# A change to a kernel

A Trainium2 kernel in raw Bass. Each change is traced through the code before it is run; then its result is given, and at the end why.

## The inputs

From the reference program:

~~~python
kernel_name = 'mk_recurrent_d1_jaxref_r4_da2846'
_drawn_inputs = setup_inputs
def setup_inputs(seed: int=0):
    np.random.seed(seed)
    _w = jnp.asarray
    def _L0_attn_setup():
        import jax, jax.numpy as jnp
        import numpy as np
        D_IN = 512
        D_OUT = 512
        NUM_HEADS = 16
        HEAD_DIM = D_OUT // NUM_HEADS
        BLOCK_SIZE = 512
        BATCH = 4
        key = jax.random.key(seed)
        k_x, k_q, k_k, k_v, k_o = jax.random.split(key, 5)
        scale = 1.0 / np.sqrt(D_IN)
        return {'x': jax.random.normal(k_x, (BATCH, BLOCK_SIZE, D_IN), dtype=jnp.float32), 'Wq': jax.random.normal(k_q, (D_OUT, D_IN), dtype=jnp.float32) * scale, 'Wk': jax.random.normal(k_k, (D_OUT, D_IN), dtype=jnp.float32) * scale, 'Wv': jax.random.normal(k_v, (D_OUT, D_IN), dtype=jnp.float32) * scale, 'Wo': jax.random.normal(k_o, (D_OUT, D_OUT), dtype=jnp.float32) * scale}
    _L0_attn_in = _L0_attn_setup()
    def _L0_ffn_setup():
        import jax, jax.numpy as jnp
        import numpy as np
        B, S, D, H = (4, 512, 512, 2048)
        def fwht(x):
            orig_shape = x.shape
            n = orig_shape[-1]
            x = x.reshape(-1, n)
            h = 1
            while h < n:
                xb = x.reshape(-1, n // (2 * h), 2, h)
                a = xb[:, :, 0, :]
                b = xb[:, :, 1, :]
                x = jnp.stack([a + b, a - b], axis=2).reshape(-1, n)
                h *= 2
            scale = jnp.asarray(1.0 / np.sqrt(n), dtype=x.dtype)
            return (x * scale).reshape(orig_shape)
        key = jax.random.key(seed)
        kx, k1, k2, k3 = jax.random.split(key, 4)
        x = jax.random.normal(kx, (B, S, D), dtype=jnp.float32)
        W1 = jax.random.normal(k1, (H, D), dtype=jnp.float32) * (1.0 / np.sqrt(D))
        W2 = jax.random.normal(k2, (D, H), dtype=jnp.float32) * (1.0 / np.sqrt(H))
        W3 = jax.random.normal(k3, (H, D), dtype=jnp.float32) * (1.0 / np.sqrt(D))
        return {'x': x, 'W1': W1, 'W2': W2, 'W3': W3}
    _L0_ffn_in = _L0_ffn_setup()
    _d = {'L0_attn_x': _L0_attn_in['x'], 'L0_attn_Wq': _L0_attn_in['Wq'], 'L0_attn_Wk': _L0_attn_in['Wk'], 'L0_attn_Wv': _L0_attn_in['Wv'], 'L0_attn_Wo': _L0_attn_in['Wo'], 'L0_ffn_W1': _L0_ffn_in['W1'], 'L0_ffn_W2': _L0_ffn_in['W2'], 'L0_ffn_W3': _L0_ffn_in['W3']}
    _x0 = _d['L0_attn_x']
    _d['L0_attn_x'] = jax.random.normal(jax.random.fold_in(jax.random.key(seed), 1), (2, 1024, 512), dtype=_x0.dtype)
    del _x0
    return _d
def setup_inputs(seed=0):
    import zlib
    import numpy as np
    out = dict(_drawn_inputs(seed))
    spreads = {}
    factors = {}
    for name, (base, spread) in spreads.items():
        noise = np.random.default_rng([zlib.crc32(name.encode()), seed]).standard_normal(out[name].shape)
        drawn = base * np.exp(spread * noise) if base else spread * noise
        out[name] = jnp.asarray(drawn.astype(out[name].dtype))
    for name, factor in factors.items():
        out[name] = (out[name] * factor).astype(out[name].dtype)
    return out
~~~

## The kernel

This version passes the check below. Parts that the changes do not touch are left out, as marked.

~~~python
import concourse.bass as bass
from concourse import mybir
from contextlib import ExitStack
import itertools
F32 = mybir.dt.float32
F32R = mybir.dt.float32r
F16 = mybir.dt.float16
BF16 = mybir.dt.bfloat16
ALU = mybir.AluOpType
ACT = mybir.ActivationFunctionType
AX = mybir.AxisListType
P = 128
B, S, D = 2, 1024, 512
HID = 2048
NH, DH = 16, 32
KT = D // P
JT = HID // P
NT = S // P
W = 512
NC = S // W
# ... lines 21 to 26 stand in the diff
VN = 2 * DH + 1
STACK = 3 * DH
STACK_LOADS = 3 * 16
QK_STORES = 2 * 16
STEPS = [(c, k) for c in range(NC) for k in range(TPC * (c + 1))]
NS = len(STEPS)
MAX_ORDER = [7, 0, 5, 1, 6, 2, 4, 3]
NE = 4
SLOTS = NH * NS
# ... lines 36 to 40 left out
MT_AT = 7
NARROW_LAST = (3,)
V_TOP = 1024.0
# ... lines 44 to 50 stand in the diff
WV_AT = {9: (0, 1), 10: (2, 3)}
MAX_BEFORE = {1: [0], 2: [1, 2], 3: [3, 4], 4: [5, 6], 5: [7]}
MT_BEFORE = 7
NB = 4
GROUPS = 4
LAST_SLAB_AT = 4
GMM = 3 * KT
# ... lines 58 to 63 stand in the diff
NORM_AT = [(1, 0), (2, 0)]
FFN_ALL = NH * GROUPS * GMM
def ffn_upto(g):
    even, last = SLOTS - NS, SLOTS + 2
    if g < even:
        return FFN_PRE + (g + 1) // NS * GROUPS * GMM + sum(FFN_SHARE[:(g + 1) % NS])
    done = FFN_PRE + even * GROUPS * GMM // NS
    return min(FFN_ALL, done + (FFN_ALL - done) * (g + 1 - even) // (last + 1 - even))
def ffn_slot(i):
    return next(g for g in range(-1, SLOTS + DRAIN) if ffn_upto(g) > i)
def build(nc, x, wq, wk, wv, wo, w1w3, w2, hadamard, out):
    qk_parts = nc.dram_tensor("qk_parts", [4, D, S], F32R, kind="Internal").ap()
# ... lines 76 to 78 left out
    with ctx:
        def sb(name, shape, dt, stack=ctx):
            return stack.enter_context(nc.sbuf_tensor(name, shape, dt))
        def bank(name, banks=1):
            return ctx.enter_context(nc.psum_tensor(name, [P, banks, W], F32))
        def sem(name):
            return ctx.enter_context(nc.semaphore(name))
        ident = sb("ident", [P, P], F32)
        had_r = sb("had_r", [P, P], F32R)
        v_scale = sb("v_scale", [P, D], F32)
        v_unscale = sb("v_unscale", [P, KT], F32)
        causal = sb("causal", [P, S], BF16)
        with ExitStack() as r:
            wv_raw = sb("wv_raw", [P, KT, D], F32, r)
            wht_mid = sb("wht_mid", [P, JT, P], F32, r)
        ctx_nat = sb("ctx_nat", [P, NT, D], F32)
        w13 = sb("w13", [P, 2, D], F32)
        stage = [sb(f"stage{i}", [P, D], F32) for i in range(3)]
# ... lines 97 to 102 stand in the diff
        w_lo = [sb(f"w{m}_lo", [P, KT, D], F32R) for m in range(3)]
        wht_in = [sb(f"wht_in{i}", [P, JT, P], F32) for i in range(2)]
        with ExitStack() as r:
            xb = sb("xb", [P, NT, D], F32, r)
        with ExitStack() as r:
            qk_st = [sb(f"qk_st{i}", [P, 2, S], F32R, r) for i in (1, 2)]
# ... lines 109 to 133 stand in the diff
        q_st = [t[:, 0, :] for t in qk_st]
        k_st = [t[:, 1, :] for t in qk_st]
        g_hi, g_lo = [sb("g_hi0", [P, JT // 2, D], F32R)], [sb("g_lo0", [P, JT // 2, D], F32R)]
        ct_hi = [sb(f"ct_hi{i}", [P, KT, P], F32R) for i in range(2)]
        ct_lo = [sb(f"ct_lo{i}", [P, KT, P], F32R) for i in range(2)]
        g_hi.append(sb("g_hi1", [P, JT // 2, D], F32R))
        g_lo.append(sb("g_lo1", [P, JT // 2, D], F32R))
        h_hi = [sb(f"h_hi{i}", [P, JT // 2, P], F32R) for i in range(2)]
        h_lo = [sb(f"h_lo{i}", [P, JT // 2, P], F32R) for i in (1, 0)][::-1]
        x_in = [sb(f"x_in{i}", [P, D], F32) for i in range(2)]
        y = [sb(f"y{i}", [P, D], F32) for i in range(2)]
        F = [bank("f0"), bank("f1")]
        SB = [bank("s0"), bank("s1")]
        M = bank("m", 2)
        X = bank("xs")
        O = bank("o")
        const_ready = sem("const_ready")
        had_in = sem("had_in")
        phase_done = sem("phase_done")
        x_loaded = [sem(f"x_loaded{i}") for i in range(len(X_PARTS))]
        weight_in = [sem(f"weight_in{i}") for i in range(5)]
        w2_in = [sem(f"w2_in{i}") for i in range(5)]
        split_hi, split_lo = sem("split_hi"), sem("split_lo")
        stats_done, mv_done, var_done, sqrt_done, newton = (
            sem(n) for n in ("stats_done", "mv_done", "var_done", "sqrt_done", "newton"))
        xn_done, xt_ps, xt_hi_done, xt_lo_done = (
            sem(n) for n in ("xn_done", "xt_ps", "xt_hi_done", "xt_lo_done"))
        proj_ps, proj_hi_done, proj_lo_done = (sem(n) for n in ("proj_ps", "proj_hi_done", "proj_lo_done"))
        wv_in, wv_abs, bound_ps, v_scale_step, unscale_ps, unscale_done = (
            sem(n) for n in ("wv_in", "wv_abs", "bound_ps", "v_scale_step", "unscale_ps", "unscale_done"))
        wv_scaled, wv_hi_done, wv_lo_done = sem("wv_scaled"), sem("wv_hi_done"), sem("wv_lo_done")
        wo_in, wo_hi_done, wo_lo_done = sem("wo_in"), sem("wo_hi_done"), sem("wo_lo_done")
# ... lines 166 to 172 stand in the diff
        scores_ps, exp_done, mask_done, p_hi_done, p_lo_done, pv_done = (
            sem(n) for n in ("scores_ps", "exp_done", "mask_done", "p_hi_done", "p_lo_done", "pv_done"))
# ... lines 175 to 180 stand in the diff
        ct_ps, ct_hi_done, ct_lo_done, attn_ps, attn_done = (
            sem(n) for n in ("ct_ps", "ct_hi_done", "ct_lo_done", "attn_ps", "attn_done"))
        w2_hi, w2_lo = ([v[:].rearrange("p k c -> p (k c)")[:, i * D:(i + 1) * D] for i in range(2)]
                        for v in (h_hi[1], h_lo[1]))
        had_ready, w2_hi_done, w2_lo_done = sem("had_ready"), sem("w2_hi_done"), sem("w2_lo_done")
        had_ps, g_hi_done, g_lo_done, g_stored = (
            sem(n) for n in ("had_ps", "g_hi_done", "g_lo_done", "g_stored"))
        g_in = [sem(f"g_in{i}") for i in range(2)]
        h_hi_done = [sem(f"h_hi_done{i}") for i in range(2)]
        h_lo_done = [sem(f"h_lo_done{i}") for i in range(2)]
        h_used = [sem(f"h_used{i}") for i in range(2)]
        silu_t, silu_s = sem("silu_t"), sem("silu_s")
        silu_a = [sem(f"silu_a{i}") for i in range(2)]
        x_again = [sem(f"x_again{i}") for i in range(2)]
        y_done = [sem(f"y_done{i}") for i in range(2)]
        y_stored = [sem(f"y_stored{i}") for i in range(2)]
# ... lines 197 to 206 left out
        def after(e, s, count):
            if count > 0:
                e.wait_ge(s, count)
# ... lines 210 to 213 left out
        QK_GROUPS = ([(c, m, o) for c in range(NC - 1) for m in range(2) for o in range(KT)]
# ... lines 215 to 217 left out
        FIRST_HEAD_GROUP = NQK - 2 * KT + 1
        FIRST_STACK = FIRST_HEAD_GROUP + 2
        def group_bank(g):
# ... lines 221 to 226 stand in the diff
        def max_parts(t):
            half = (t + 1) * P // 2
            if t >= TPC:
                return M[:].rearrange("p b w -> p (b w)")[:, W - half:W + half], [(0, half), (half, 2 * half)]
            return X[:, 0, 0:(t + 1) * P], [(0, (t + 1) * P)]
        def ct_bank(t):
            return (X[:, 0, :], M[:, 1, :])[t] if t < 2 else SB[t % 2][:, 0, :]
        def had_bank(a):
            return (X, O)[a % 2][:, 0, :]
        def diagonal(s):
            c, k = STEPS[s]
# ... lines 238 to 248 left out
        def hidden_part(n, c):
            return hidden[:, n % NH:n % NH + 1, c * W:(c + 1) * W]
# ... lines 251 to 257 left out
        CTX_PLAN = {}
        for q in range(0, SLOTS, TPC):
            at = min(q // NS * NS + CTX_AT[q % NS // TPC], SLOTS + 2)
# ... lines 261 to 269 left out
        def _(sp):
# ... lines 271 to 276 left out
            def load_first(b):
                xv = x[b].rearrange("(t p) d -> p t d", p=P)
                def load_part(i):
                    at = slice(*X_PARTS[i])
                    sp.dma_start(xb[:, at, :], xv[:, at, :]).then_inc(x_loaded[i], 16)
# ... lines 282 to 300 left out
            def project(b):
# ... lines 302 to 308 left out
                for g, (c, m, o) in enumerate(QK_GROUPS):
                    sp.wait_ge(proj_lo_done, b * NG + g + 1)
                    for part, src in enumerate((qk_hi, qk_lo)):
                        sp.dma_start(qk_parts[2 * m + part, o * P:(o + 1) * P, c * W:(c + 1) * W].bitcast(F32),
                                     src[g % NB][:].bitcast(F32)).then_inc(qk_stored[g % NB], 16)
# ... lines 314 to 318 left out
                    if g == FIRST_STACK:
                        for i in range(NB):
                            sp.wait_ge(qk_stored[i], (b * (NQK // NB) + (FIRST_HEAD_GROUP - i) // NB + 1) * QK_STORES)
# ... lines 322 to 326 left out
                for i in range(NB):
                    sp.wait_ge(qk_stored[i], (b + 1) * (NQK // NB) * QK_STORES)
                load_w13(b * NH + 1)
                store_maxima(b * NH)
            def load_w13(n):
# ... lines 332 to 335 left out
                sp.dma_start(w13[:], w1w3[n % NH]).then_inc(w13_in, 16)
# ... lines 337 to 341 left out
            def heads(b):
                n0 = b * NH
# ... lines 344 to 356 left out
                sp.wait_ge(w13_lo_done, 4 * (n0 + NH))
# ... lines 358 to 361 left out
                sp.wait_ge(p_lo_done, (n0 + NH) * NS)
                if b == 0:
                    sp.wait_ge(wht_stored, D // P * 16)
# ... lines 365 to 371 left out
            def tail(b):
                if b == 0:
                    for a in range(0, JT, 2):
# ... lines 375 to 378 left out
                        half, at = divmod(a, JT // 2)
# ... lines 380 to 382 left out
                else:
                    sp.wait_ge(g_stored, JT * 16)
# ... lines 385 to 422 left out
        def _(pool):
# ... lines 424 to 431 left out
            def slab_step(s, st, half, part):
# ... lines 433 to 450 left out
                if n > 1:
                    at = (slice(None), slice(part * n // 2, (part + 1) * n // 2))
                    o, a, c = dv[at][:, :, half, :], sv[at][:, :, 0, :], sv[at][:, :, 1, :]
                else:
                    at = slice(part * h * P // 2, (part + 1) * h * P // 2)
                    o, a, c = dv[:, :, half, at], sv[:, :, 0, at], sv[:, :, 1, at]
                pool.tensor_tensor(o, a, c, ALU.subtract if half else ALU.add).then_inc(wht_step, 1)
# ... lines 458 to 462 left out
            def mask(q):
                pool.wait_ge(exp_done, q + 1)
                pool.sem_inc(mask_begun, 1)
                e = expd[q % NE][:, 0:P]
                pool.affine_select(out=e, in_=e, compare_op=ALU.is_ge, fill=0.0, base=0, pattern=[[1, P]],
                                   channel_multiplier=-1).then_inc(mask_done, 1)
# ... lines 469 to 475 stand in the diff
                pool.tensor_tensor(o_sb[c][:, :, 0:DH], o_sb[c][:, :, 0:DH], o_sb[c][:, :, DH:2 * DH], ALU.add
                                   ).then_inc(sum_done, 1)
# ... lines 478 to 480 left out
                pool.tensor_tensor(ctx_nat[:, c * TPC:(c + 1) * TPC, j * DH:(j + 1) * DH], o_sb[c][:, :, 0:DH],
                                   rden[c][:].unsqueeze(2).broadcast_to([P, TPC, DH]), ALU.mult
# ... lines 483 to 487 left out
            def heads(b):
                for j in range(NH):
                    n = b * NH + j
                    for s in range(TPC):
                        mask(n * NS + s)
                    if j > 0:
# ... lines 494 to 500 stand in the diff
                    mask(n * NS + 2 * TPC)
                    combine(n, 0)
                    for s in range(2 * TPC + 1, NS):
# ... lines 504 to 507 left out
                        if b == 0 and 0 <= of < 8 and s >= NS - 2:
                            slab_step(D // P - 1, of // 2, of % 2, s - NS + 2)
                combine(b * NH + NH - 1, 1)
            for b in range(B):
                if b > 0:
                    pool.wait_ge(h_used[1], 1 + b * NT)
# ... lines 514 to 519 stand in the diff
                for piece in range(4):
                    w13_low(b * NH, piece)
                if b == 0:
# ... lines 523 to 526 left out
        def _(act):
            def split_weight(b, i):
                act.wait_ge(weight_in[i % 5], weights_loaded(b, i))
                act.activation(w_hi[i // KT][:, i % KT, :], raw[i % 5], ACT.Copy).then_inc(split_hi, 1)
            def split_wv(b, kt):
                act.wait_ge(wv_scaled, b * KT + kt + 1)
                act.activation(w_hi[2][:, kt, :], wv_raw[:, kt, :], ACT.Copy).then_inc(wv_hi_done, 1)
            def root(b, half):
                c = slice(half * TPC, (half + 1) * TPC)
                act.wait_ge(var_done, 2 * b + half + 1)
                act.activation(std[:, c], var[:, c], ACT.Sqrt).then_inc(sqrt_done, 1)
            def xt(b, t):
                act.wait_ge(xt_ps, b * NT + t + 1)
                if b > 0 and t == 0:
# ... lines 541 to 546 stand in the diff
                    if b > 0 or g >= NB:
                        act.wait_ge(qk_stored[g % NB], (b * NQK + g) // NB * QK_STORES)
                    act.activation(qk_hi[g % NB][:], group_bank(g), ACT.Copy,
                                   scale=SCALE if QK_GROUPS[g][1] == 0 else 1.0).then_inc(proj_hi_done, 1)
# ... lines 551 to 557 left out
                for g in range(NQK):
# ... lines 559 to 563 left out
                        root(b, 1)
                    for t in XT_AFTER.get(g, ()):
                        xt(b, t)
# ... lines 567 to 574 stand in the diff
                for t in range(NT):
                    g = NQK + t
                    act.wait_ge(proj_ps, b * NG + g + 1)
                    act.activation(vparts[:, t, :, 0:DH], group_bank(g).rearrange("p (h d) -> p h d", h=NH),
                                   ACT.Copy).then_inc(proj_hi_done, 1)
                    if t == MT_BEFORE - 1:
                        maxima_hi(b * NH)
            def exp(q):
                c, k = STEPS[q % NS]
                start, need, end = score_cols(c, k)
                act.wait_ge(scores_ps, q + 1)
                after(act, p_lo_done, q - NE + 1)
                act.activation(expd[q % NE][:, 0:end - need], SB[q % 2][:, 0, need - start:end - start],
                               ACT.Exp).then_inc(exp_done, 1)
            def probs_hi(q):
                n, s = divmod(q, NS)
                _, need, end = score_cols(*STEPS[s])
                act.wait_ge(exp_done, q + 1)
                if diagonal(s) is not None:
                    act.wait_ge(mask_done, masks_before(n, s) + 1)
                after(act, pv_done, q - NS + 1)
                act.activation(p_hi[s][:], expd[q % NE][:, 0:end - need], ACT.Copy
                               ).then_inc(p_hi_done, 1)
            def copy_o(n, c):
                act.wait_ge(pv_done, n * NS + (NS if c else TPC))
                after(act, ctx_done, (n - 1) * NC + c + 1)
                act.activation(o_sb[c][:], O[:, 0, 0:TPC * VN].rearrange("p (t v) -> p t v", v=VN), ACT.Copy
                               ).then_inc(o_copied, 1)
            def tanh(n, c):
                act.wait_ge(ffn_ps, n * GROUPS + 2 * c + 1)
                if n == 3 * KT and c == 0:
# ... lines 606 to 616 stand in the diff
                act.activation(m_hi[:], X[0:NT, 0, 0:P], ACT.Copy, scale=-1.0).then_inc(m_hi_done, 1)
            def heads(b):
                n0 = b * NH
                act.preload_act_table(ACT.Exp)
                act.wait_ge(split_lo, split_no(b, NQ))
                for i in range(NB):
                    act.wait_ge(qk_stored[i], (b + 1) * (NQK // NB) * QK_STORES)
                for g in range(SLOTS + DRAIN):
                    j, s = divmod(g, NS)
                    if s == COPY_AT[0] and j < NH:
                        copy_o(n0 + j, 0)
                    if s == COPY_AT[1] and j > 0:
                        copy_o(n0 + j - 1, 1)
                    if g < SLOTS:
                        exp(n0 * NS + g)
                    if 1 <= g <= SLOTS:
                        probs_hi(n0 * NS + g - 1)
# ... lines 634 to 639 stand in the diff
                        maxima_hi(n0 + MT_PLAN[g - 1])
                    if 0 <= g - SLOTS - CT_AT - 1 < 2:
                        ct_high(b, g - SLOTS - CT_AT - 1)
            def ct_high(b, t):
# ... lines 644 to 646 left out
                act.activation(ct_hi[t % 2][:], ct_bank(t).rearrange("p (k c) -> p k c", k=KT),
                               ACT.Copy).then_inc(ct_hi_done, 1)
            def tail(b):
                def hidden_hi(t, halves=(0, 1)):
                    for i in halves:
                        act.wait_ge(h_used[i], 1 + t + b * NT)
                        act.activation(h_hi[i][:], hidden[:, i * (JT // 2):(i + 1) * (JT // 2), bass.ds(t * P, P)],
                                       ACT.Copy).then_inc(h_hi_done[i], 1)
                def w2_high(a):
# ... lines 656 to 658 left out
                    act.activation(w2_hi[a % 2], raw[a % 5], ACT.Copy).then_inc(w2_hi_done, 1)
                def attn_copy(t):
                    act.wait_ge(attn_ps, b * NT + t + 1)
                    act.activation(ctx_nat[:, t, :], M[:, t % 2, :], ACT.Copy).then_inc(attn_done, 1)
# ... lines 663 to 682 left out
                def gate(tp, i):
                    act.wait_ge(h_used[1], 1 + tp * 2 + (i + 1 + b * NT))
                    act.wait_ge(y_stored[i], 1 + (tp + b * NT // 2) * 16)
                    act.activation(y[i][:], F[i][:, 0, :], ACT.Tanh, scale=0.5).then_inc(silu_t, 1)
# ... lines 687 to 709 left out
        def _(dve):
            begin_at_one(dve, *silu_a)
            def split_weight(b, i):
                dve.wait_ge(split_hi, split_no(b, i) + 1)
                hi, lo = w_hi[i // KT], w_lo[i // KT]
                dve.tensor_tensor(lo[:, i % KT, :], raw[i % 5], hi[:, i % KT, :].bitcast(F32),
                                  ALU.subtract).then_inc(split_lo, 1)
            def wv_absolute(kt):
# ... lines 718 to 720 left out
                dve.scalar_tensor_tensor(w_lo[2][:, kt, :], w, -1.0, w, ALU.mult, ALU.max).then_inc(wv_abs, 1)
# ... lines 722 to 735 left out
            def scale_wv(b, kt):
                dve.wait_ge(v_scale_step, 2)
                dve.wait_ge(wv_in, (b + 1) * 16)
                dve.tensor_tensor(wv_raw[:, kt, :], wv_raw[:, kt, :], v_scale[:], ALU.mult).then_inc(wv_scaled, 1)
            def split_wv(b, kt):
                dve.wait_ge(wv_hi_done, b * KT + kt + 1)
                dve.tensor_tensor(w_lo[2][:, kt, :], wv_raw[:, kt, :], w_hi[2][:, kt, :].bitcast(F32),
                                  ALU.subtract).then_inc(wv_lo_done, 1)
# ... lines 744 to 749 left out
            def normalise(b, half):
# ... lines 751 to 760 left out
                dve.scalar_tensor_tensor(tmp[:, c], tmp[:, c], 0.5, var[:, c], ALU.mult, ALU.mult).then_inc(newton, 1)
                dve.wait_ge(newton, 4 * n + 2)
                dve.scalar_tensor_tensor(tmp[:, c], std[:, c], 0.5, tmp[:, c], ALU.mult, ALU.add).then_inc(newton, 1)
# ... lines 764 to 766 left out
                for t in tiles:
                    dve.tensor_scalar(xb[:, t, :], xb[:, t, :], mv[:, t, 0:1], rstd[:, t:t + 1],
                                      ALU.subtract, ALU.mult).then_inc(xn_done, 1)
            def xt(b, t):
                dve.wait_ge(xt_hi_done, b * NT + t + 1)
# ... lines 772 to 777 stand in the diff
                    ps, hi = group_bank(g), qk_hi[g % NB][:].bitcast(F32)
                    dve.scalar_tensor_tensor(qk_lo[g % NB][:], ps, SCALE if QK_GROUPS[g][1] == 0 else 1.0, hi,
                                             ALU.mult, ALU.subtract).then_inc(proj_lo_done, 1)
# ... lines 781 to 788 left out
                for g in range(NQK):
                    qk(g)
                    if g == SPLIT_WK_AFTER:
                        for i in range(KT, 2 * KT):
                            split_weight(b, i)
                    if b == 0 and g == ROOT_AFTER:
# ... lines 795 to 800 stand in the diff
                                wv_absolute(kt)
                        if g == BOUND_AFTER:
# ... lines 803 to 812 left out
                for t in range(NT):
                    heads_of = lambda v: v.rearrange("p (h d) -> p h d", h=NH)
                    for r in MAX_BEFORE.get(t, []):
                        maxima(b * NH, r)
                    g = NQK + t
# ... lines 818 to 825 stand in the diff
                    maxima(b * NH + 1, r)
            def maxima(n, r):
                t = MAX_ORDER[r]
# ... lines 829 to 832 left out
                dve.tensor_tensor_reduce(out=bank, in0=bank,
                                         in1=causal[:, S - width:S], scale=1.0, scalar=LOWEST, op0=ALU.add,
                                         op1=ALU.max, accum_out=mx[n % 2][:, t:t + 1]).then_inc(max_done, 1)
            def maxima_lo(n):
                dve.wait_ge(m_hi_done, n + 1)
                dve.scalar_tensor_tensor(m_lo[:], X[0:NT, 0, 0:P], -1.0, m_hi[:].bitcast(F32), ALU.mult,
                                         ALU.subtract).then_inc(m_lo_done, 1)
            def probs_lo(q):
                s = q % NS
                _, need, end = score_cols(*STEPS[s])
# ... lines 843 to 845 left out
            def split_wo(b, kt):
# ... lines 847 to 852 left out
                dve.scalar_tensor_tensor(wo_lo[:, kt, :], w13[:, kt % 2, :], v_unscale[:, kt:kt + 1],
                                         wo_hi[:, kt, :].bitcast(F32), ALU.mult, ALU.subtract
# ... lines 855 to 858 left out
            def gate(n, c):
                dve.wait_ge(tanh_done, n * NC + c + 1)
                dve.scalar_tensor_tensor(hidden_part(n, c), hidden_part(n, c), 1.0, F[0][:], ALU.add, ALU.mult
                                         ).then_inc(gate_done, 1)
# ... lines 863 to 870 stand in the diff
                    j, s = divmod(g, NS)
                    for jm, r in MAX_PLAN.get(g - 1, []):
                        maxima(n0 + jm, r)
                    if 1 <= g <= SLOTS:
                        probs_lo(n0 * NS + g - 1)
                    if s == COPY_AT[0] and j < NH:
                        denominators(n0 + j, 0)
                    if s == COPY_AT[1] and j > 0:
                        denominators(n0 + j - 1, 1)
                    for jf, c, m in GROUP_PLAN.get(g - 1, []):
                        if m == 0:
# ... lines 882 to 887 stand in the diff
                        maxima_lo(n0 + MT_PLAN[g - 1])
                    if 0 <= g - SLOTS - CT_AT - 1 < 2:
                        ct_low(b, g - SLOTS - CT_AT - 1)
            def ct_low(b, t):
                dve.wait_ge(ct_hi_done, b * NT + t + 1)
                dve.tensor_tensor(ct_lo[t % 2][:], ct_bank(t).rearrange("p (k c) -> p k c", k=KT),
                                  ct_hi[t % 2][:].bitcast(F32), ALU.subtract).then_inc(ct_lo_done, 1)
            def tail(b):
                def hidden_lo(t, halves=(0, 1)):
                    for i in halves:
                        dve.wait_ge(h_hi_done[i], t + (b * NT + 1))
                        dve.tensor_tensor(h_lo[i][:],
                                          hidden[:, i * (JT // 2):(i + 1) * (JT // 2), bass.ds(t * P, P)],
                                          h_hi[i][:].bitcast(F32), ALU.subtract).then_inc(h_lo_done[i], 1)
# ... lines 902 to 907 left out
                if b == 0:
                    dve.wait_ge(hidden_done, NH * NC)
# ... lines 910 to 924 left out
                def finish(tp, i):
# ... lines 926 to 930 left out
                    dve.tensor_tensor(y[i][:].unsqueeze(1), y[i][:].unsqueeze(1), ctx_nat[:, bass.ds(t, 1), :],
                                      ALU.mult).then_inc(silu_s, 1)
# ... lines 933 to 961 left out
        def _(pe):
# ... lines 963 to 965 left out
                pe.matmul(o, a_hi, b_lo, start=False, stop=False)
                return pe.matmul(o, a_lo, b_hi, start=False, stop=last)
# ... lines 968 to 974 stand in the diff
                mm.then_inc(xt_ps, 1)
            def keep_busy(times):
                for _ in range(times):
                    pe.transpose(F[1][:, 0, 0:P], ident[:], ident[:])
            def project(b):
                def first_groups():
                    def products(g, p):
                        r = QK_GROUPS[g][2]
                        w, v = (w_hi, w_hi, w_lo)[p][0], (xt_hi, xt_lo, xt_hi)[p]
# ... lines 984 to 995 left out
                    pe.wait_ge(xt_lo_done, b * NT + TPC)
# ... lines 997 to 1001 left out
                def group(g):
# ... lines 1003 to 1007 left out
                    if g < NQK:
                        c, m, r = QK_GROUPS[g]
                        pe.wait_ge(xt_lo_done, b * NT + (c + 1) * TPC)
# ... lines 1011 to 1029 left out
                for g in range(2, NG):
# ... lines 1031 to 1038 left out
                    for t in XT_AFTER.get(g, ()):
                        transpose_xn(b, t)
                    if b == 0 and g == BOUND_AFTER:
# ... lines 1042 to 1047 stand in the diff
                ffn(b * NH, 0, FFN_PRE)
# ... lines 1049 to 1063 stand in the diff
                    pe.wait_ge(stack_in[n % NH % 3], stacks_loaded(n))
                if r == 1:
# ... lines 1066 to 1071 stand in the diff
                                   start=True, stop=True)
                mm.then_inc(max_ps, 1)
            def transpose_maxima(n):
                pe.wait_ge(max_done, (n + 1) * NT)
                pe.transpose(X[0:NT, 0, 0:P], mx[n % 2][:], ident[:]).then_inc(mt_ps, 1)
            def scores(q):
                n, s = divmod(q, NS)
                c, k = STEPS[s]
                start, _, end = score_cols(c, k)
# ... lines 1081 to 1083 left out
                pe.matmul(SB[q % 2][:, 0, 0:end - start], k_st[n % NH % 3][0:STACK + 2, k * P:(k + 1) * P],
                          q_st[n % NH % 3][0:STACK + 2, start:end], start=True, stop=True).then_inc(scores_ps, 1)
            def context(q):
                n, s = divmod(q, NS)
                c, k = STEPS[s]
                _, need, end = score_cols(c, k)
# ... lines 1090 to 1095 left out
                for t in range(need // P, end // P):
                    at = t * P - need
# ... lines 1098 to 1103 left out
            def ffn(n, first, end):
                for i in range(first, end):
                    g, k = divmod(i, GMM)
                    c, m = divmod(g, 2)
                    kt, p = divmod(k, 3)
                    if i == 0:
                        pe.wait_ge(w13_lo_done, 4 * (n + 1))
                    if g == 1 and k == 0 and n % NH == 0:
                        pe.wait_ge(proj_lo_done, (n // NH + 1) * NG)
# ... lines 1113 to 1119 stand in the diff
            def heads(b):
# ... lines 1121 to 1136 stand in the diff
                        scores(n0 * NS + g)
                    for first, end in CTX_PLAN.get(g, []):
                        for q in range(first, end):
# ... lines 1140 to 1145 stand in the diff
                        pe.wait_ge(m_lo_done, n0 + NH)
                        for t in range(2):
                            transpose_ctx(b, t)
            def transpose_ctx(b, t):
                if t == 2:
                    pe.wait_ge(exp_done, (b + 1) * NH * NS)
# ... lines 1152 to 1159 left out
            def tail(b):
# ... lines 1161 to 1188 left out
                def down(tp, i):
                    t = tp * 2 + i
                    pe.wait_ge(silu_a[i], 1 + tp + b * NT // 2)
                    for h in range(2):
                        pe.wait_ge(h_lo_done[h], t + (b * NT + 1))
                        if b == 0 and t == 0:
                            pe.wait_ge(g_lo_done, (h + 1) * (JT // 2))
# ... lines 1196 to 1202 left out
                pe.wait_ge(hidden_done, (b + 1) * NH * NC)
# ... lines 1204 to 1243 left out
~~~

## The check

Each version is built for the chip and then run in the instruction-level simulator with its race detector on. The run must end, and the outputs must be finite and agree with the reference within bounds. A version can fail by a data race, a semaphore race, a deadlock, NaN or inf, wrong values, a read of memory that it has not written, or a refusal by the build. The simulator fills memory that was never written with NaN and refuses most reads of bytes that still belong to an earlier tile.

## Change 1, to the kernel above

~~~diff
--- before.py
+++ after.py
@@ -21,6 +21,8 @@
 TPC = W // P
 SCALE = float(DH) ** -0.5
 EPS = 1e-5
+ONES_AFTER = [3, 4, 5]
+X_TOP = 2048.0
 W2_SCALE = 0.5 * float(HID) ** -0.5
 MASKED = -1e38
 VC = 66
@@ -44,7 +46,7 @@
 LOWEST = -3e38
 CTX_AT = [7, 10, 15]
 COPY_AT = [8, 4]
-W13_AT = 2
+SUM_AT, SUM_PS_AT, W13_AT = 0, 2, 3
 WO_AT = [1, 2, 7, 9]
 WV_ABS_AFTER = {5: (0, 1), 6: (2, 3)}
 BOUND_AFTER = 8
@@ -58,6 +60,9 @@
 FFN_SHARE = [4, 5, 4, 3, 5, 3, 4, 4, 4, 3, 5, 4]
 X_PARTS = [(0, 1), (1, 2), (2, 3), (3, 4), (4, 6), (6, 8)]
 XT_AFTER = {4: (4,), 5: (5,), 6: (6, 7)}
+X16_AFTER = {2: (0,), 3: (1,), 4: (2, 3), 7: (6, 7), 8: (4,), 9: (5,)}
+X16_ORDER = [t for g in sorted(X16_AFTER) for t in X16_AFTER[g]]
+SUM_AFTER, SUM_PS_AFTER = 2 * KT, 3 * KT + 1
 SPLIT_WK_AFTER, ROOT_AFTER = 1, 2
 BUSY_FIRST, BUSY_LAST = 42, 6
 STATS_AT = [(0, 1), (1, 1)]
@@ -97,6 +102,9 @@
         stats = sb("stats", [P, NT, 6], F32)
         mv = sb("mv", [P, NT, 2], F32)
         var, std, rstd, tmp = (sb(n, [P, NT], F32) for n in ("var", "std", "rstd", "tmp"))
+        w13_ssq = sb("w13_ssq", [P, JT], F32)
+        w13_pow, w13_scale, w13_half, w13_unscale = (
+            sb(n, [P, JT], F32) for n in ("w13_pow", "w13_scale", "w13_half", "w13_unscale"))
         with ExitStack() as r:
             hidden = sb("hidden", [P, JT, S], F32, r)
         w_hi = [sb(f"w{m}_hi", [P, KT, D], F32R) for m in range(3)]
@@ -109,25 +117,32 @@
         wo_hi = sb("wo_hi", [P, KT, D], F32R)
         wo_lo = sb("wo_lo", [P, KT, D], F32R)
         with ExitStack() as r:
-            xt_hi = sb("xt_hi", [P, KT, S], F32R, r)
-            xt_lo = sb("xt_lo", [P, KT, S], F32R, r)
-            w13_hi0 = sb("w13_hi0", [P, 2, D], F32R, r)
-            w13_lo0 = sb("w13_lo0", [P, 2, D], F32R, r)
-            vparts = sb("vparts", [P, NT, NH, VC], F16, r)
+            widths = [min(W, (c + 1) * W - k * P) for c, k in STEPS]
+            with ExitStack() as q:
+                xt_hi = sb("xt_hi", [P, KT, S], F32R, q)
+                xt_lo = sb("xt_lo", [P, KT, S], F32R, q)
+            p_hi = [sb(f"p_hi{s}", [P, widths[s]], F16, r) for s in range(NS)]
+            p_lo = [sb(f"p_lo{s}", [P, widths[s]], F16, r) for s in range(NS)]
+            sb("room_after_p", [P, 4 * KT * S - 2 * sum(widths)], F16, r)
+            w13_hi0 = sb("w13_hi0", [P, 2, D], F16, r)
+            w13_lo0 = sb("w13_lo0", [P, 2, D], F16, r)
             mx = [sb(f"mx{i}", [P, NT], F32, r) for i in range(2)]
             m_hi = sb("m_hi", [NT, P], F32R, r)
             m_lo = sb("m_lo", [NT, P], F32R, r)
+            ones_r = sb("ones_r", [P, P], F32R, r)
+            qk_lo3 = sb("qk_lo3", [P, W], F32R, r)
+            sb("room_before_x", [P, 2 * D - 2 * NT - 3 * P - W], F32, r)
+            x16_hi = sb("x16_hi", [P, KT, S], F16, r)
+            x16_lo = sb("x16_lo", [P, KT, S], F16, r)
+            vparts = sb("vparts", [P, NT, NH, VC], F16, r)
             with ExitStack() as q:
                 qk_hi = [sb(f"qk_hi{i}", [P, W], F32R, q) for i in range(NB)]
-                qk_lo = [sb(f"qk_lo{i}", [P, W], F32R, q) for i in range(NB)]
-                ones_r = sb("ones_r", [P, P], F32R, q)
+                qk_lo = [*(sb(f"qk_lo{i}", [P, W], F32R, q) for i in range(NB - 1)), qk_lo3]
                 had = sb("had", [P, P], F32, q)
-            w13_hi = [w13_hi0, sb("w13_hi1", [P, 2, D], F32R, r)]
-            w13_lo = [w13_lo0, sb("w13_lo1", [P, 2, D], F32R, r)]
+            w13_hi = [w13_hi0, sb("w13_hi1", [P, 2, D], F16, r)]
+            w13_lo = [w13_lo0, sb("w13_lo1", [P, 2, D], F16, r)]
             expd = [*stage, sb("expd3", [P, W], F32, r)]
-            widths = [min(W, (c + 1) * W - k * P) for c, k in STEPS]
-            p_hi = [sb(f"p_hi{s}", [P, widths[s]], F16, r) for s in range(NS)]
-            p_lo = [sb(f"p_lo{s}", [P, widths[s]], F16, r) for s in range(NS)]
+            sb("room_before_o", [P, 13 * P], F32, r)
             o_sb = [sb(f"o_sb{i}", [P, TPC, VN], F32, r) for i in range(NC)]
             rden = [sb(f"rden{i}", [P, TPC], F32, r) for i in range(NC)]
             qk_st.insert(0, sb("qk_st0", [P, 2, S], F32R, r))
@@ -166,7 +181,7 @@
         qk_stored = [sem(f"qk_stored{i}") for i in range(NB)]
         wht_loaded = [sem(f"wht_loaded{i}") for i in range(2)]
         wht_step, wht_stored = sem("wht_step"), sem("wht_stored")
-        ones_ready = sem("ones_ready")
+        ones_ready, ssq_ready = sem("ones_ready"), sem("ssq_ready")
         stack_in = [sem(f"stack_in{i}") for i in range(3)]
         max_ps, max_done, mt_ps, m_hi_done, m_lo_done, m_in = (
             sem(n) for n in ("max_ps", "max_done", "mt_ps", "m_hi_done", "m_lo_done", "m_in"))
@@ -175,6 +190,8 @@
         max_begun, mask_begun = sem("max_begun"), sem("mask_begun")
         o_copied, rden_done, sum_done, ctx_done = (
             sem(n) for n in ("o_copied", "rden_done", "sum_done", "ctx_done"))
+        x16_hi_done, x16_lo_done = sem("x16_hi_done"), sem("x16_lo_done")
+        w13_scaled, w13_sum, w13_sum_ps, w13_scale_step = sem("w13_scaled"), sem("w13_sum"), sem("w13_sum_ps"), sem("w13_scale_step")
         w13_in, w13_hi_done, w13_lo_done = sem("w13_in"), sem("w13_hi_done"), sem("w13_lo_done")
         ffn_ps, tanh_done, gate_done, hidden_done = (
             sem(n) for n in ("ffn_ps", "tanh_done", "gate_done", "hidden_done"))
@@ -221,6 +238,10 @@
             return (F[0], O if g < NQK else SB[0], X if g < NQK else O, F[1])[g % 4][:, 0, :]
         def xt_bank(t):
             return (SB[0][:, 0, :], SB[1][:, 0, :], M[:, 0, :], M[:, 1, :])[t % 4]
+        def w13_sum_bank(n):
+            return M[:, 0, W - 1:W] if n == 0 else X[:, 0, W - 1:W]
+        def x16_no(b, t):
+            return b * NT + X16_ORDER.index(t) + 1
         def score_cols(c, k):
             need, end = max(c * W, k * P), (c + 1) * W
             return min(need, end - 2 * P), need, end
@@ -469,7 +490,11 @@
             def w13_low(n, piece):
                 pool.wait_ge(w13_hi_done, n + 1)
                 at = (slice(None), piece // 2, slice(piece % 2 * (D // 2), (piece % 2 + 1) * (D // 2)))
-                pool.tensor_tensor(w13_lo[n % 2][at], w13[at], w13_hi[n % 2][at].bitcast(F32), ALU.subtract
+                if piece % 2 == 0:
+                    pool.tensor_scalar(w13[:, piece // 2, :], w13[:, piece // 2, :], w13_scale[:, n % NH:n % NH + 1],
+                                       None, ALU.mult).then_inc(w13_scaled, 1)
+                pool.wait_ge(w13_scaled, 2 * n + piece // 2 + 1)
+                pool.tensor_tensor(w13_lo[n % 2][at], w13[at], w13_hi[n % 2][at], ALU.subtract
                                    ).then_inc(w13_lo_done, 1)
             def combine(n, c):
                 pool.wait_ge(o_copied, n * NC + c + 1)
@@ -494,7 +519,7 @@
                         combine(n - 1, 1)
                     if j + 1 < NH:
                         for piece in range(4):
-                            pool.wait_ge(exp_done, n * NS + 4 + piece)
+                            pool.wait_ge(exp_done, n * NS + 5 + piece)
                             w13_low(n + 1, piece)
                     if n < 2:
                         late_steps(1)
@@ -514,6 +539,7 @@
                 pool.memset(vparts[:, :, :, 2 * DH:VN], 1.0).then_inc(ones_ready, 1)
                 if b == 0:
                     pool.memset(ones_r[:].bitcast(F32), 1.0).then_inc(ones_ready, 1)
+                    pool.memset(w13_ssq[:], 0.0).then_inc(ssq_ready, 1)
                     pool.wait_ge(xn_done, NT)
                     transform_slab(0)
                     transform_slab(1)
@@ -541,6 +567,10 @@
                     act.wait_ge(h_used[0], 1 + b * NT)
                 act.activation(xt_hi[:, :, t * P:(t + 1) * P], xt_bank(t).rearrange("p (k c) -> p k c", k=KT),
                                ACT.Copy).then_inc(xt_hi_done, 1)
+            def x16(b, t):
+                act.wait_ge(xt_lo_done, b * NT + t + 1)
+                act.activation(x16_hi[:, :, t * P:(t + 1) * P], xt_bank(t).rearrange("p (k c) -> p k c", k=KT),
+                               ACT.Copy, scale=X_TOP).then_inc(x16_hi_done, 1)
             def project(b):
                 def qk(g):
                     act.wait_ge(proj_ps, b * NG + g + 1)
@@ -567,8 +597,11 @@
                     if g - 1 in WV_AT:
                         for kt in WV_AT[g - 1]:
                             split_wv(b, kt)
-                    if g == 2 * KT:
-                        w13_high(b * NH)
+                    for t in X16_AFTER.get(g, ()):
+                        x16(b, t)
+                    if b == 0 and g == SUM_AFTER:
+                        w13_squares(0)
+                w13_high(b * NH)
                 if b == 0:
                     act.wait_ge(had_in, 16)
                     act.activation(had_r[:], had[:], ACT.Copy).then_inc(had_ready, 1)
@@ -606,11 +639,21 @@
                     act.wait_ge(wht_step, D // P * 16)
                 if n == 3 * KT + 2 and c == 0:
                     act.wait_ge(wht_stored, D // P * 16)
-                act.activation(hidden_part(n, c), F[0][:], ACT.Tanh, scale=0.5).then_inc(tanh_done, 1)
+                after(act, w13_scale_step, 5 * (n + 1) if n < NH else 0)
+                act.activation(hidden_part(n, c), F[0][:], ACT.Tanh, scale=w13_half[:, n % NH:n % NH + 1]).then_inc(tanh_done, 1)
+            def w13_squares(n):
+                act.wait_ge(w13_in, (n + 1) * 16)
+                act.wait_ge(ssq_ready, 1)
+                after(act, ffn_ps, (n - 1) * GROUPS)
+                act.activation(w13_hi[n % 2][:], w13[:], ACT.Square, accum_out=w13_ssq[:, n:n + 1]
+                               ).then_inc(w13_sum, 1)
             def w13_high(n):
+                if n < NH:
+                    act.wait_ge(w13_scale_step, 5 * (n + 1))
                 act.wait_ge(w13_in, (n + 1) * 16)
                 after(act, ffn_ps, (n - 1) * GROUPS)
-                act.activation(w13_hi[n % 2][:], w13[:], ACT.Copy).then_inc(w13_hi_done, 1)
+                act.activation(w13_hi[n % 2][:], w13[:], ACT.Copy, scale=w13_scale[:, n % NH:n % NH + 1]
+                               ).then_inc(w13_hi_done, 1)
             def maxima_hi(n):
                 act.wait_ge(mt_ps, n + 1)
                 after(act, m_in, n * 32)
@@ -634,6 +677,8 @@
                     for jf, c, m in GROUP_PLAN.get(g - 1, []):
                         if m == 0:
                             tanh(n0 + jf, c)
+                    if b == 0 and s == SUM_AT and j + 1 < NH:
+                        w13_squares(j + 1)
                     if s == W13_AT and j + 1 < NH:
                         w13_high(n0 + j + 1)
                     if g - 1 in MT_PLAN:
@@ -772,6 +817,27 @@
                 at = (slice(None), slice(None), slice(t * P, (t + 1) * P))
                 dve.tensor_tensor(xt_lo[at], xt_bank(t).rearrange("p (k c) -> p k c", k=KT),
                                   xt_hi[at].bitcast(F32), ALU.subtract).then_inc(xt_lo_done, 1)
+            def x16(b, t):
+                dve.wait_ge(x16_hi_done, x16_no(b, t))
+                at = (slice(None), slice(None), slice(t * P, (t + 1) * P))
+                dve.scalar_tensor_tensor(x16_lo[at], xt_bank(t).rearrange("p (k c) -> p k c", k=KT), X_TOP,
+                                         x16_hi[at], ALU.mult, ALU.subtract).then_inc(x16_lo_done, 1)
+            def scale_of_w13(n):
+                at = (slice(None), slice(n, n + 1))
+                power, scale = (v[at].bitcast(mybir.dt.int32) for v in (w13_pow, w13_scale))
+                dve.wait_ge(w13_sum_ps, n + 1)
+                dve.tensor_scalar(power, w13_sum_bank(n).bitcast(mybir.dt.int32), 1, 0x7F800000,
+                                  ALU.logical_shift_right, ALU.bitwise_and).then_inc(w13_scale_step, 1)
+                dve.wait_ge(w13_scale_step, 5 * n + 1)
+                dve.tensor_scalar(scale, power, 0x7F800000, 0, ALU.bitwise_xor, ALU.bitwise_or
+                                  ).then_inc(w13_scale_step, 1)
+                dve.tensor_scalar(w13_half[at], w13_pow[at], 2.0 ** 49 / X_TOP, None, ALU.mult
+                                  ).then_inc(w13_scale_step, 1)
+                dve.scalar_tensor_tensor(w13_unscale[at], w13_pow[at], 2.0 ** 100 / X_TOP ** 2, w13_pow[at], ALU.mult,
+                                         ALU.mult).then_inc(w13_scale_step, 1)
+                dve.wait_ge(w13_scale_step, 5 * n + 2)
+                dve.tensor_scalar(w13_scale[at], w13_scale[at], 2.0 ** -51, 2.0 ** 76, ALU.mult, ALU.min
+                                  ).then_inc(w13_scale_step, 1)
             def project(b):
                 def qk(g):
                     dve.wait_ge(proj_hi_done, b * NG + g + 1)
@@ -795,6 +861,10 @@
                         normalise(b, 1)
                     for t in XT_AFTER.get(g, ()):
                         xt(b, t)
+                    for t in X16_AFTER.get(g, ()):
+                        x16(b, t)
+                    if b == 0 and g == SUM_PS_AFTER:
+                        scale_of_w13(0)
                     if b == 0:
                         if g in WV_ABS_AFTER:
                             for kt in WV_ABS_AFTER[g]:
@@ -818,8 +888,9 @@
                     dve.wait_ge(proj_hi_done, b * NG + g + 1)
                     dve.tensor_tensor(vparts[:, t, :, DH:2 * DH], heads_of(group_bank(g)), vparts[:, t, :, 0:DH],
                                       ALU.subtract).then_inc(proj_lo_done, 1)
-                    if 3 <= t < 6:
-                        dve.memset(k_st[t - 3][STACK:STACK + 2, :].bitcast(F32), 1.0).then_inc(ones_ready, 1)
+                    if t in ONES_AFTER:
+                        dve.memset(k_st[ONES_AFTER.index(t)][STACK:STACK + 2, :].bitcast(F32), 1.0
+                                   ).then_inc(ones_ready, 1)
                     if t == MT_BEFORE - 1:
                         maxima_lo(b * NH)
                 for r in range(FIRST_MAX_AT.count(None)):
@@ -863,8 +934,9 @@
             def hide(n, c):
                 dve.wait_ge(gate_done, n * NC + c + 1)
                 dve.wait_ge(ffn_ps, n * GROUPS + 2 * c + 2)
-                dve.tensor_tensor(hidden_part(n, c), hidden_part(n, c), F[1][:], ALU.mult
-                                  ).then_inc(hidden_done, 1)
+                after(dve, w13_scale_step, 5 * (n + 1) if n < NH else 0)
+                dve.scalar_tensor_tensor(hidden_part(n, c), hidden_part(n, c), w13_unscale[:, n % NH:n % NH + 1],
+                                         F[1][:], ALU.mult, ALU.mult).then_inc(hidden_done, 1)
             def heads(b):
                 n0 = b * NH
                 for g in range(SLOTS + DRAIN):
@@ -882,6 +954,8 @@
                             gate(n0 + jf, c)
                         else:
                             hide(n0 + jf, c)
+                    if b == 0 and s == SUM_PS_AT and j + 1 < NH:
+                        scale_of_w13(j + 1)
                     if g - 1 in WO_PLAN:
                         split_wo(b, WO_PLAN[g - 1])
                     if g - 1 in MT_PLAN:
@@ -968,7 +1042,7 @@
             def transpose_xn(b, t):
                 pe.wait_ge(xn_done, b * NT + t + 1)
                 if t >= 4:
-                    pe.wait_ge(xt_lo_done, b * NT + t - 3)
+                    pe.wait_ge(x16_lo_done, x16_no(b, t - 4))
                 for kt in range(KT):
                     mm = pe.transpose(xt_bank(t)[:, kt * P:(kt + 1) * P], xb[:, t, kt * P:(kt + 1) * P],
                                       ident[:])
@@ -1042,6 +1116,8 @@
                         bound_of_v()
                     if b == 0 and g == 3 * KT:
                         transpose_v_scale()
+                    if b == 0 and g == SUM_PS_AFTER:
+                        sum_of_squares(0)
                 for r in range(FIRST_MAX_AT.count(None)):
                     maxima(b * NH + 1, r)
                 pe.wait_ge(proj_lo_done, (b + 1) * NG - 3)
@@ -1049,15 +1125,22 @@
             def bound_of_v():
                 pe.wait_ge(ones_ready, 2)
                 pe.wait_ge(xt_lo_done, NT)
+                pe.wait_ge(x16_lo_done, x16_no(0, 6))
                 for kt in range(KT):
                     pe.wait_ge(wv_abs, kt + 1)
                     pe.matmul(M[:, 0, :], ones_r[:], w_lo[2][:, kt, :], start=kt == 0, stop=kt == KT - 1
                               ).then_inc(bound_ps, 1)
             def transpose_v_scale():
                 pe.wait_ge(v_scale_step, 2)
+                pe.wait_ge(x16_lo_done, x16_no(0, 7))
                 for kt in range(KT):
                     mm = pe.transpose(M[:, 1, kt * P:(kt + 1) * P], v_scale[:, kt * P:(kt + 1) * P], ident[:])
                 mm.then_inc(unscale_ps, 1)
+            def sum_of_squares(n):
+                pe.wait_ge(w13_sum, n + 1)
+                after(pe, max_done, n * NT + MAX_ORDER.index(1) + 1 if n else 0)
+                pe.matmul(w13_sum_bank(n), ones_r[:].bitcast(F32), w13_ssq[:, n:n + 1], start=True, stop=True
+                          ).then_inc(w13_sum_ps, 1)
             def maxima(n, r):
                 t, q, k = MAX_ORDER[r], q_st[n % NH % 3], k_st[n % NH % 3]
                 if r == 0:
@@ -1066,6 +1149,8 @@
                     after(pe, m_lo_done, n)
                 else:
                     after(pe, max_done, n * NT + r - 1)
+                if t == 2 and 0 < n < NH:
+                    pe.wait_ge(w13_scale_step, 5 * n + 1)
                 bank, parts = max_parts(t) if t else (X[:, 0, 0:2 * P], [(0, 2 * P)])
                 for at, end in parts:
                     mm = pe.matmul(bank[:, at:end], q[0:STACK, t * P:(t + 1) * P], k[0:STACK, at:end],
@@ -1113,7 +1198,7 @@
                     if k == 0:
                         after(pe, hidden_done if m else gate_done, n * NC + c)
                     w = (w13_hi, w13_hi, w13_lo)[p][n % 2][:, m, kt * P:(kt + 1) * P]
-                    v = (xt_hi, xt_lo, xt_hi)[p][:, kt, c * W:(c + 1) * W]
+                    v = (x16_hi, x16_lo, x16_hi)[p][:, kt, c * W:(c + 1) * W]
                     mm = pe.matmul(F[m][:, 0, :], w, v, start=k == 0, stop=k == GMM - 1)
                     if k == GMM - 1:
                         mm.then_inc(ffn_ps, 1)
@@ -1121,16 +1206,21 @@
                 n0 = b * NH
                 pe.wait_ge(ones_ready, 4 * (b + 1) + 1)
                 pe.wait_ge(proj_lo_done, (b + 1) * NG - 2)
+                def some_ffn(at, upto):
+                    while at < upto:
+                        j, i = divmod(at, GROUPS * GMM)
+                        end = min(GROUPS * GMM, i + upto - at)
+                        ffn(n0 + j, i, end)
+                        at += end - i
                 for g in range(SLOTS + DRAIN):
                     last = g % NS in NARROW_LAST
                     if g < SLOTS and not last:
                         scores(n0 * NS + g)
                     at = ffn_upto(g - 1)
-                    while at < ffn_upto(g):
-                        j, i = divmod(at, GROUPS * GMM)
-                        end = min(GROUPS * GMM, i + ffn_upto(g) - at)
-                        ffn(n0 + j, i, end)
-                        at += end - i
+                    kept = 1 if g in CTX_PLAN and g < SLOTS else 0
+                    some_ffn(at, ffn_upto(g) - kept)
+                    if b == 0 and g % NS == SUM_PS_AT and g // NS + 1 < NH:
+                        sum_of_squares(g // NS + 1)
                     for jm, r in MAX_PLAN.get(g, []):
                         maxima(n0 + jm, r)
                     if g < SLOTS and last:
@@ -1140,6 +1230,7 @@
                             context(n0 * NS + q)
                     if g in MT_PLAN:
                         transpose_maxima(n0 + MT_PLAN[g])
+                    some_ffn(ffn_upto(g) - kept, ffn_upto(g))
                     if g == SLOTS + CT_AT:
                         pe.wait_ge(ctx_done, (n0 + NH - 1) * NC + 1)
                         pe.wait_ge(max_done, (n0 + NH) * NT)
~~~

### Trace

1. Hunks in order.
- Constants: ONES_AFTER, X_TOP=2048, SUM_AT=0, SUM_PS_AT=2, W13_AT 2→3, X16_AFTER, X16_ORDER=[0,1,2,3,6,7,4,5], SUM_AFTER=8, SUM_PS_AFTER=13.
- SBUF: five [P,16] statistics tensors. p_hi/p_lo move over xt_hi/xt_lo. w13 hi/lo become F16. x16_hi/x16_lo, qk_lo3 and padding are new.
- Semaphores: ssq_ready, x16_hi_done/x16_lo_done, w13_scaled, w13_sum, w13_sum_ps, w13_scale_step. Column 511 of M bank 0 or of X holds the sum.
- Pool: in-place scale of w13, ssq memset, exp wait 4→5.
- Act: x16, w13_squares, scaled w13_high (moved past the loop), Tanh with w13_half.
- DVE: x16, scale_of_w13, k_st memset via ONES_AFTER, hide with unscale.
- PE: x16 waits, sum_of_squares, t==2 wait, FFN on x16, one matmul kept until after the contexts.

2. Space. The widths sum to 1280+3328=4608, so p takes 18432 B. room_after_p is (16384-9216)·2=14336 B, together 32768, exactly xt_hi+xt_lo. The F16 w13 pair adds 4096, to 36864. mx 64 + m_hi, m_lo, ones_r 1536 + qk_lo3 2048 + padding 448 = 4096, to 40960. x16 takes 16384, to 57344; vparts 16896, to 74240. Then w13_hi1/lo1 4096, expd3 2048, room 6656, o_sb 2080, rden 32, qk_st0 8192, by plain sum to 97344. By the same plain sum the old layout came to 97920, and the statistics add 320. Peak space does not grow.

3. Does p over xt race? PE reads xt in the projections. probs_hi follows `act.wait_ge(exp_done, q + 1)`, and exp follows scores_ps. The Trainium skill's TensorE page says MATMULs start and complete in program order, so scores_ps implies that the projection reads are over. p_lo follows p_hi. FFN now reads x16, so later heads do not touch xt. Closed.

4. Other overlays. o_sb0 starts 12800 B after the qk block's base and lies over qk_lo2. Act waits for every qk_stored before heads, so those bytes are free. o_sb1 lies over had, which Act has already converted. w13_hi1 lies over qk_hi0, and squares(1) comes after the same waits. ct_lo0/1 lie over mx, m_hi, m_lo, ones_r and qk_lo3. `pe.wait_ge(m_lo_done, n0 + NH)` and the max_done wait precede transpose_ctx, and ones_r is used only in batch 0 up to head 14's slot 2.

5. Batch 1 reuse. qk_hi lies over h_hi and h_lo1. Act's xt waits h_used[0], and each qk write waits proj_ps, which comes after the old tail matmuls in PE order. vparts lies over g_lo1 and 512 B of h_hi0; Pool has `pool.wait_ge(h_used[1], 1 + b * NT)`. In tail 1 the SP loads of g over p and x16 use waits in lines left out; nothing printed decides them.

6. Project banks. Transpose 4 waits x16 count 1 (tile 0, g=2), 5 waits 2 (g=3), 6 and 7 wait 3 and 4 (g=4), while PE issues them at g=4,5,6. No engine waits forward. Tiles 6,7 convert at g=7. bound_of_v on M0 waits x16_no(0,6)=5 and the M1 transpose waits x16_no(0,7)=6. Tile 4 in SB[0] is read at g=8, long before group 17 writes SB[0]. FFN follows `pe.wait_ge(proj_lo_done, (b + 1) * NG - 3)`, later on DVE than x16(5) at g=9, so all x16 bytes exist.

7. Is the scale right? The variance gives a sum near 131072/512=256, exponent 135. Shift and mask give exponent 67, so pow=2^-60. Xor gives 188, or 2^61; times 2^-51 is 2^10. half = 2^-60·2^49/2^11 = 2^-22 = 0.5/(2^10·2^11). unscale = 2^-42 = 1/(2^21)². Normalised x is at most √512·2048≈46341, below the F16 limit. Weights become some hundreds at most. The sums near 2^21 fit fp32.

8. Steps of scale_of_w13. Power is waited for with 5n+1. The scale is rewritten after 5n+2, reached by the second op, since the queue is in order. Act's high and tanh wait 5(n+1). ssq is zeroed under ssq_ready, and PE has passed ones_ready 2 before it reads ones_r. The bitcast integer read of PSUM is a 4-byte read, which is legal.

9. Pool w13_low. Piece 0 scales half 0 and waits 2n+1; piece 2 scales half 1 and waits 2n+2. For n=0 these are 1 and 2, for n=31 they are 63 and 64. That wait also covers the Q7 core skew. w13_hi_done orders Act's read before the in-place write. The square scratch in w13_hi[n%2] waits ffn_ps (n-1)·4, which PE reaches by slot 12(n-1)-1.

10. The sum in X. sum_of_squares(n) waits max_done 8n+4, so t=1's read of X is over. The next X user, t==2, waits 5n+1, when DVE has read column 511. With t=1 issued before slot 2 and t=2 from slot 2 on, no cycle forms. MAX_PLAN itself is left out, so that placement is not confirmed.

11. Sum 0 in M0. DVE reads it after group 13's low part. maxima(0,0) writes M0 before V tile 1. The printed lines show no direct wait for w13_scale_step there, and bank reuse at group 16 would reach only group 12. maxima's own waits and the v_unscale consumer of M1 stand partly in lines left out. The question stays open as the riskiest ordering.

12. Kept matmul. FFN_SHARE is at least 3, so `ffn_upto(g) - kept` never falls below the start, and each index runs once. Contexts at slots 7, 10 and 15 need p_lo from earlier DVE iterations, while tanh and hide use plan g-1. No circular wait appears.

13. Weighing. Arithmetic, layout, counts and legality hold on the printed lines. The riskiest new access is the sum column: in X it is closed by `pe.wait_ge(w13_scale_step, 5 * n + 1)`, while for n=0 in M0 a race stays possible but unproved. The forecast is a pass, with a data race as the main alternative.

Verdict before the run: it passes the check (chance of passing: 70 in 100).

### Result

The version passed the check.

## Why change 1 passed

A near version failed with a data race:

~~~text
RaceCondition: Single-core race (core 0)
WRITE(qk_st2) without proper synchronization with prior op READ(xt_lo) which is PE instruction #381, but this WRITE is only synchronized with PE instructions through #378. The current op is SDMA packets on HWDGE queue of SP (qSPDynamicHW) engines 0,1,2,3,4,5,6,7,8,9,10,11,12,13,14,15 (#63 on engine 0).
Prior Instruction I-9561 :  PE Matmult out=[dt.float32@f1_set:[[512, 128], [1, 512]]] in=[dt.float32r@w2_hi_set:[[2048, 128], [1, 512]], dt.float32r@xt_lo_set+896:[[4096, 128], [1, 128]]] start_tensor_calc=False stop_tensor_calc=False tile_size=(128, 128) tile_position=(0, 0) 
[cut]
~~~

From that version to this one:

~~~diff
--- before.py
+++ after.py
@@ -22,5 +22,5 @@
 SCALE = float(DH) ** -0.5
 EPS = 1e-5
-ONES_AFTER = [3, 4, 7]
+ONES_AFTER = [3, 4, 5]
 X_TOP = 2048.0
 W2_SCALE = 0.5 * float(HID) ** -0.5
@@ -114,5 +114,5 @@
             xb = sb("xb", [P, NT, D], F32, r)
         with ExitStack() as r:
-            qk_st = [sb(f"qk_st{i}", [P, 2, S], F32R, r) for i in (0, 1)]
+            qk_st = [sb(f"qk_st{i}", [P, 2, S], F32R, r) for i in (1, 2)]
         wo_hi = sb("wo_hi", [P, KT, D], F32R)
         wo_lo = sb("wo_lo", [P, KT, D], F32R)
@@ -124,6 +124,5 @@
             p_hi = [sb(f"p_hi{s}", [P, widths[s]], F16, r) for s in range(NS)]
             p_lo = [sb(f"p_lo{s}", [P, widths[s]], F16, r) for s in range(NS)]
-            qk_st.append(sb("qk_st2", [P, 2, S], F32R, r))
-            sb("room_after_p", [P, 4 * KT * S - 2 * sum(widths) - 4 * S], F16, r)
+            sb("room_after_p", [P, 4 * KT * S - 2 * sum(widths)], F16, r)
             w13_hi0 = sb("w13_hi0", [P, 2, D], F16, r)
             w13_lo0 = sb("w13_lo0", [P, 2, D], F16, r)
@@ -132,5 +131,6 @@
             m_lo = sb("m_lo", [NT, P], F32R, r)
             ones_r = sb("ones_r", [P, P], F32R, r)
-            sb("room_before_x", [P, 2 * D - 2 * NT - 3 * P], F32, r)
+            qk_lo3 = sb("qk_lo3", [P, W], F32R, r)
+            sb("room_before_x", [P, 2 * D - 2 * NT - 3 * P - W], F32, r)
             x16_hi = sb("x16_hi", [P, KT, S], F16, r)
             x16_lo = sb("x16_lo", [P, KT, S], F16, r)
@@ -138,12 +138,13 @@
             with ExitStack() as q:
                 qk_hi = [sb(f"qk_hi{i}", [P, W], F32R, q) for i in range(NB)]
-                qk_lo = [sb(f"qk_lo{i}", [P, W], F32R, q) for i in range(NB)]
+                qk_lo = [*(sb(f"qk_lo{i}", [P, W], F32R, q) for i in range(NB - 1)), qk_lo3]
                 had = sb("had", [P, P], F32, q)
             w13_hi = [w13_hi0, sb("w13_hi1", [P, 2, D], F16, r)]
             w13_lo = [w13_lo0, sb("w13_lo1", [P, 2, D], F16, r)]
             expd = [*stage, sb("expd3", [P, W], F32, r)]
-            sb("room_before_o", [P, 15 * P], F32, r)
+            sb("room_before_o", [P, 13 * P], F32, r)
             o_sb = [sb(f"o_sb{i}", [P, TPC, VN], F32, r) for i in range(NC)]
             rden = [sb(f"rden{i}", [P, TPC], F32, r) for i in range(NC)]
+            qk_st.insert(0, sb("qk_st0", [P, 2, S], F32R, r))
         q_st = [t[:, 0, :] for t in qk_st]
         k_st = [t[:, 1, :] for t in qk_st]
~~~

Stack buffers are filled by SP DMA while the V groups of the same projection still read `xt_hi` and `xt_lo`, so a stack buffer may not share bytes with either. This rule comes from the code's layout and the message.

In the near version `qk_st2` followed p, which takes 18432 B. It filled 18432 to 26624 of the region, inside `xt_lo` (16384 to 32768). The message pairs that DMA write with a PE read of `xt_lo+896`, the V product of tile 7. SP was ordered only through PE #378, the read is #381. `ONES_AFTER = [3, 4, 7]` delayed only the DVE memset of the third `k_st`, not the load.

Here `for i in (1, 2)` puts those two over `xb`, and `qk_st.insert(0, ...)` puts `qk_st0` last. The tight spot is the projection block, also live then. With `qk_lo3` moved out it runs from 74240 to 89088. `sb("room_before_o", [P, 13 * P], F32, r)` brings `qk_st0` to 89152 or higher, at least 64 B above it. Of the buffers of the heads, what remains over xt is p, written by Act and DVE only after `scores_ps`, which follows the projection matmuls on PE.

The trace in hindsight. The forecast was right. Steps 2 to 4 decided the layout: step 2's sums give 89152 or more as the start of `qk_st0`, and step 3 shows that p over xt is ordered. One sentence of step 2 is false: "Peak space does not grow". It compares only the ends of the heads' buffers. The tail buffers from `g_hi0` to `y1` start at the same base and take 98304 B, more than 97920, so the five statistics tensors below them raise the peak by 320 B; the build accepted it. The trace never asked where the stack DMA lands during projection, neither against xt nor against the projection block, although its own sums answer it; that was the near version's fault. Steps 5, 10 and 11 rested on left-out lines, and step 12 used `FFN_SHARE` without treating the last head's separate formula. The pass settles the open doubt over `w13_sum_bank(0)` in M and the tail loads for the simulator's check only; a chip was not run.

To carry over. When buffers are overlaid anew, list every DMA that fills one before the phase ends, and compare its byte range with each operand still read in that phase; delaying another engine's write to the buffer does not order the DMA.
